# A change to a kernel

A Trainium2 kernel in raw Bass. Each change is traced through the code before it is run; then its result is given, and at the end why.

## The inputs

From the reference program:

~~~python
kernel_name = 'mk_flamingo_gated_d2_seqx_r4_1784e0'
~~~

The reference program's inputs, by name, type and shape:

~~~text
x: float32 [4, 512, 512]
itok_BxS_13_99985: int32 [4, 512]
ctx_2048: float32 [4, 512, 512]
g_xattn: float32 [2]
g_ffn: float32 [2]
L0_ffn_w_gate: float32 [2048, 512]
L0_ffn_w_up: float32 [2048, 512]
L0_ffn_w_down: float32 [512, 2048]
L1_xattn_gamma: float32 []
L1_ffn_gate_w: float32 [512, 64]
L1_ffn_bias: float32 [64]
L1_ffn_w_gate: float32 [64, 512, 192]
L1_ffn_w_up: float32 [64, 512, 192]
L1_ffn_w_down: float32 [64, 192, 512]
L1_ffn_ws_gate: float32 [512, 192]
L1_ffn_ws_up: float32 [512, 192]
L1_ffn_ws_down: float32 [192, 512]
~~~

## The kernel

This version passes the check below. Parts that the changes do not touch are left out, as marked.

~~~python
from contextlib import ExitStack, contextmanager
import numpy as np
import concourse.bass as bass
from concourse import mybir
F32 = mybir.dt.float32
BF16 = mybir.dt.bfloat16
FP8 = mybir.dt.float8e4
F32R = mybir.dt.float32r
I32 = mybir.dt.int32
I16 = mybir.dt.int16
ALU = mybir.AluOpType
ACT = mybir.ActivationFunctionType
AX = mybir.AxisListType
P = 128
D = 512
B, S = 4, 512
T = B * S
NT = T // P
KD = D // P
# ... lines 20 to 34 left out
HEADS = 8
DH = D // HEADS
# ... lines 37 to 41 left out
FR = F1 - P
ARENA_COLS = 14 * 1024
ROWS = T + CAP
RW = D + E1
def need(eng, sem, value):
    if isinstance(value, int) and value <= 0:
        return
    eng.wait_ge(sem, value)
def stand(eng):
    eng.nop(nofuse=True)
class Steps:
    def __init__(self, eng, sem, done=0):
        self.eng, self.sem, self.fixed = eng, sem, done
        self.turn, self.per = None, 0
    def link(self, ins, plain=False):
        ins.then_inc(self.sem, 1)
        self.fixed += 1
        self.eng.wait_ge(self.sem, self.fixed if self.turn is None else self.turn * self.per + self.fixed)
        if plain:
            stand(self.eng)
        return ins
    @contextmanager
    def loop(self, count, per):
        start = self.fixed
        with self.eng.Fori(0, count) as turn:
            self.turn, self.per = turn, per
            yield turn
            self.turn = None
        assert self.fixed - start == per, (self.fixed - start, per)
        self.fixed = start + count * per
def build(nc, x, ids, ctx, g_xattn, g_ffn, w_gate, w_up, w_down, gamma, gate_w, bias,
          ew_gate, ew_up, ew_down, sw_gate, sw_up, sw_down, out):
    x_v = x.rearrange("b (r p) d -> p (b r) d", p=P)
    ctx_v = ctx.rearrange("b (r p) d -> p (b r) d", p=P)
# ... lines 76 to 79 left out
    with ExitStack() as st:
        def sb(name, shape, dt=F32):
            return st.enter_context(nc.sbuf_tensor(name, shape, dt))
        def sem(name):
            return st.enter_context(nc.semaphore(name))
        chains = {}
        def steps(eng, name):
            if name not in chains:
                chains[name] = Steps(eng, sem(f"{name}_steps"))
            chains[name].eng = eng
            return chains[name]
        X = sb("X", [P, NT, D])
        CT = sb("CT", [P, B, KD, S])
        SLAB = sb("SLAB", [P, 48 * 256])
        XNT = sb("XNT", [P, KD, T])
        ident = sb("ident", [P, P])
# ... lines 96 to 100 left out
        tgate = sb("tgate", [P, 8])
        gam = sb("gam", [P, 1])
        stats = sb("stats", [P, NT, 6])
        mv = sb("mv", [P, NT, 2])
        rstd = sb("rstd", [P, NT])
# ... lines 106 to 108 left out
        place = ExitStack()
        whole = [place.enter_context(nc.sbuf_tensor("ARENA", [P, ARENA_COLS], F32))]
        used = [0]
        def arena(cols, dt=F32):
            a = whole[0][:, used[0]:used[0] + cols]
            used[0] += cols
            assert used[0] <= whole[0].shape[1], used[0]
            return a if dt is F32 else a.bitcast(dt)
# ... lines 117 to 120 left out
        def bank(n, m=1):
            return PS[:, 512 * n:512 * (n + m)]
# ... lines 123 to 150 left out
        with nc.Block() as block:
            @block.sync
            def _(sp):
                sp.dma_start(idi[0:NT, :], ids_v).then_inc(ids_in, 16)
                sp.dma_start(gates[:, 0:2], g_xattn.rearrange("(a n) -> a n", a=1).to_broadcast([P, 2])).then_inc(g_in, 16)
                sp.dma_start(gates[:, 2:4], g_ffn.rearrange("(a n) -> a n", a=1).to_broadcast([P, 2])).then_inc(g_in, 16)
                sp.dma_start(gam[:, :], gamma.rearrange("(a n) -> a n", a=1).to_broadcast([P, 1])).then_inc(g_in, 16)
                for g in range(4):
                    sp.dma_start(X[:, 4 * g:4 * g + 4, :], x_v[:, 4 * g:4 * g + 4, :]).then_inc(x_in[g], 16)
                for r in range(4):
                    sp.dma_start(cbuf[:, r, :], ctx_v[:, r, :]).then_inc(c_in[r], 16)
                with sp.Fori(1, B) as b:
                    for r in range(4):
                        sp.wait_ge(c_turned, b * 4 + (r - 3))
                        sp.dma_start(cbuf[:, r, :], ctx_v[:, bass.ds(b * 4 + r, 1), :]
                                     .rearrange("p a d -> p (a d)")).then_inc(c_in[r], 16)
            @block.gpsimd
            def _(pool):
# ... lines 169 to 183 left out
                def deviations(g):
# ... lines 185 to 187 left out
                    pool.tensor_tensor(rstd[:, four], rstd[:, four], neg_half[:, 0:1].to_broadcast([P, 4]), ALU.pow).then_inc(rstd_ready, 1)
# ... lines 189 to 207 left out
            def _(dve):
# ... lines 209 to 258 left out
                def normal_four(g):
                    dve.wait_ge(rstd_ready, g + 1)
                    for i in range(4 * g, 4 * g + 4):
                        need(dve, scattered[i % 8], 16 * (i // 8))
                        dve.tensor_scalar(hbuf[:, i % 8, :], X[:, i, :], mv[:, i, 0:1], rstd[:, i:i + 1],
                                          ALU.subtract, ALU.mult).then_inc(h_ready, 1)
# ... lines 265 to 284 left out
            def _(pe):
                pe.wait_ge(made, 1)
                pe.wait_ge(idf_ready, 1)
                pe.transpose(bank(0)[:, 0:NT], idf[0:NT, :], ident[0:NT, 0:NT]).then_inc(id_turned, 1)
# ... lines 289 to 305 left out
            def _(act):
                own = steps(act, "act")
                act.wait_ge(g_in, 48)
                own.link(act.activation(tgate[:, 0:4], gates[:, :], ACT.Tanh))
                own.link(act.activation(tgate[:, 4:5], tgate[:, 1:2], ACT.Copy, scale=gam[:, 0:1]))
                own.link(act.activation(tgate[:, 5:6], tgate[:, 2:3], ACT.Copy, scale=float(4 ** A_SHIFT)))
                with act.Fori(0, B) as b:
                    for r in range(4):
                        act.wait_ge(c_turned, b * 4 + (r + 1))
                        act.activation(CT[:, bass.ds(b, 1), :, r * P:(r + 1) * P].rearrange("p a k s -> p (a k) s"),
                                       bank(4 + r % 2).rearrange("p (k s) -> p k s", k=KD), ACT.Copy).then_inc(ct_out, 1)
# ... lines 317 to 353 left out
        def one(v, i):
            if isinstance(i, int):
                return v[:, i, :]
            return v[:, bass.ds(i, 1), :].rearrange("p a d -> p (a d)")
        def live(i, shift, low=0, high=NT):
            return not isinstance(i, int) or low <= i + shift < high
        def walk(eng, step, first, pairs, last):
            for j in range(first):
                step(j, j % 2)
            with eng.Fori(0, pairs) as turn:
                for par in range(2):
                    step(turn * 2 + (first + par), par)
            for j in range(first + 2 * pairs, last):
                step(j, j % 2)
        with nc.Block() as block:
            @block.sync
            def _(sp):
                def load_h(j, r):
                    sp.dma_start(hin[:, r, :], one(slot_in_v, j)).then_inc(h_in[r], 16)
                def load_w(n, par, c=None, r=None):
                    need(sp, wy_ready, n - 1)
                    sp.dma_start(wraw[:, par, 0:D], one(w_gate_v, n)).then_inc(w_in[par], 16)
                    sp.dma_start(wraw[:, par, D:2 * D], one(w_up_v, n)).then_inc(w_in[par], 16)
                    src = w_down_v[:, n // 4, n % 4, :] if c is None else \
                        w_down_v[:, bass.ds(c, 1), r, :].rearrange("p a d -> p (a d)")
                    sp.dma_start(wraw[:, par, 2 * D:3 * D], src).then_inc(w_in[par], 16)
                def store_y(j, par):
                    sp.wait_ge(y_out, j + 1)
                    sp.dma_start(one(slot_out_v, j), ysb[:, par, :]).then_inc(y_stored[par], 16)
# ... lines 383 to 417 left out
            def _(pe):
# ... lines 419 to 458 left out
                def step(j, par, r, count=None):
                    e_now, e_next = expert(j), expert(j + 1)
                    if not isinstance(j, int):
                        pe.wait_ge(h_in[r], count)
                    turn_h(j + 1, r)
                    turn_a(j, par)
                    z(j + 1, 1 - par, e_next)
                    y(j, par, e_now)
                    if not isinstance(j, int) or j < NT:
                        turn_w(j)
# ... lines 469 to 479 left out
            def _(act):
                def ht(j, par):
                    act.wait_ge(h_turned, j + 1)
                    need(act, z_done, j - 1)
                    act.activation(hT[:, par, :], bank(0), ACT.Copy).then_inc(ht_out, 1)
# ... lines 485 to 488 left out
                def at(j, par):
                    act.wait_ge(a_turned, j + 1)
                    need(act, y_done, j - 1)
                    act.activation(aT[:, par, :], bank(1), ACT.Copy).then_inc(at_out, 1)
                def y(j, par):
                    act.wait_ge(y_done, j + 1)
                    act.activation(ysb[:, par, :], bank(4 + par), ACT.Copy).then_inc(y_out, 1)
                def weights(n, c, r):
                    act.wait_ge(wq_turned, n + 1)
                    src = bank(6, 2).bitcast(BF16).rearrange("p (m k s) -> p m k s", m=4, k=KD)
                    cols = bass.ds(n * P, P) if not isinstance(n, int) else slice(n * P, n * P + P)
                    act.activation(WGT[:, :, cols], src[:, 0], ACT.Copy)
                    act.activation(WUT[:, :, cols], src[:, 1], ACT.Copy)
                    part = bass.ds(c * 4, 4) if not isinstance(c, int) else slice(4 * c, 4 * c + 4)
                    act.activation(WDT[:, part, r * P:(r + 1) * P], src[:, 2], ACT.Copy).then_inc(wq_out, 1)
                def step(j, q, turn=None):
                    par = q % 2
                    if live(j, 1, high=SLOTS):
                        ht(j + 1, 1 - par)
                    at(j, par)
                    if turn is not None:
                        weights(j - 1, turn if q else turn - 1, (q + 3) % 4)
                    elif 0 < j <= NT:
                        weights(j - 1, (j - 1) // 4, (j - 1) % 4)
                    if live(j, 1, high=SLOTS):
                        silu(j + 1, 1 - par)
                    if turn is None:
                        need(act, y_stored[par], 16 * (j // 2))
                    else:
                        act.wait_ge(y_stored[par], turn * 32 + 16 * (q // 2))
                    y(j, par)
# ... lines 520 to 529 left out
            def _(dve):
# ... lines 531 to 535 left out
                def scales(n, r, count=None):
# ... lines 537 to 540 left out
                    dve.tensor_scalar(winv[:, r, :].bitcast(I16), wm[:, r, :].bitcast(I16), -1.0, float(254 << 7),
                                      ALU.mult, ALU.add).then_inc(winv_ready, 1)
# ... lines 543 to 557 left out
                def step(j, q, count=None):
                    if live(j, 2):
                        scales(j + 2, (q + 2) % 4, count)
                    if live(j, 1):
                        sizes(j + 1, (q + 1) % 4)
                    if live(j, 0):
                        rounded_back(j, q % 4)
                    if live(j, 1, high=SLOTS):
                        product(j + 1, (q + 1) % 2)
# ... lines 567 to 578 left out
            def _(pool):
                def normal(n, r):
                    par = r % 2
                    pool.wait_ge(winv_ready, n + 1)
                    need(pool, wu_ready, n - 1)
                    stand(pool)
                    pool.tensor_tensor(blocks(wy[:, par, :]), blocks(wraw[:, par, :]), spread(winv[:, r, :]), ALU.mult).then_inc(wy_ready, 1)
                def push(n, par):
# ... lines 587 to 589 left out
                    pool.tensor_tensor(wu[:, par, :], ws[:, par, :], wy[:, par, :], ALU.add).then_inc(wu_ready, 1)
                def step(j, q):
                    if live(j, 2):
                        normal(j + 2, (q + 2) % 4)
                    if live(j, 1):
                        push(j + 1, (q + 1) % 2)
# ... lines 596 to 632 left out
        def part(a, i):
            return a[:, i:i + 1] if isinstance(i, int) else a[:, bass.ds(i, 1)]
        def flat(a, i, c):
            return a[:, i, c:c + 1] if isinstance(i, int) else a[:, bass.ds(i, 1), c:c + 1].rearrange("p a d -> p (a d)")
# ... lines 637 to 641 left out
        with nc.Block() as block:
            @block.gpsimd
            def _(pool):
# ... lines 645 to 670 left out
                def gather_four(g):
                    for i in range(4 * g, 4 * g + 4):
                        if g:
                            pool.wait_ge(yg_in[i % 4], 16 * g)
                        pool.indirect_dma_start(yg[:, i, :], None, slot_out,
                                                bass.IndirectOffsetOnAxis(ap=slot[:, i:i + 1], axis=0)).then_inc(yg_in[i % 4], 16)
# ... lines 677 to 682 left out
                def step(i, par):
                    if live(i, -1):
                        back_i(i - 1, 1, 1 - par)
                    if live(i, 1):
                        back_h(i + 1, 1 - par)
                    if live(i, 2):
                        deviation(i + 2, par)
                    if live(i, 0):
                        normal_i(i, 0, par)
                    if live(i, 2):
                        normal_h(i + 2)
                    if live(i, 0):
                        back_i(i, 0, par)
                        normal_i(i, 1, par)
# ... lines 697 to 706 left out
            def _(dve):
                own = steps(dve, "dve")
                def enter(i, r, count):
# ... lines 710 to 712 left out
                    own.link(dve.scalar_tensor_tensor(out=one(X, i), in0=one(yg, i), scalar=tgate[:, 0:1], in1=one(X, i),
                                                      op0=ALU.mult, op1=ALU.add), plain=True)
                    own.link(dve.bn_stats(st1[:, par, :], one(X, i)), plain=True)
                    dve.bn_aggr(mv1[:, par, :], st1[:, par, :]).then_inc(x1_ready, 1)
                def measure_h(i, par):
# ... lines 718 to 720 left out
                    own.link(dve.tensor_scalar(hn, one(X, i), mv1[:, par, 0:1], rs1[:, par:par + 1], ALU.subtract, ALU.mult))
                    own.link(dve.tensor_reduce(hmax, blocks(hn), AX.X, ALU.max, apply_absolute_value=True))
                    own.link(dve.tensor_scalar(hm[:, par, :].bitcast(I32), hmax.bitcast(I32), EXP_MASK, None, ALU.bitwise_and))
                    dve.tensor_scalar(hinv.bitcast(I32), hm[:, par, :].bitcast(I32), -1.0, MX_INV, ALU.mult, ALU.add).then_inc(hinv_ready, 1)
                def cast_h(i):
                    dve.wait_ge(hy_ready, i + 1)
                    need(dve, qh_ready, i)
                    stand(dve)
# ... lines 729 to 735 left out
                def measure_i(i, h, par):
# ... lines 737 to 739 left out
                    own.link(dve.tensor_reduce(imax, blocks(inter[:, par, h, :]), AX.X, ALU.max, apply_absolute_value=True))
                    own.link(dve.tensor_scalar(im[:, par, h, :].bitcast(I32), imax.bitcast(I32), EXP_MASK, None, ALU.bitwise_and))
                    dve.tensor_scalar(iinv[:, h, :].bitcast(I32), im[:, par, h, :].bitcast(I32), -1.0, MX_INV,
                                      ALU.mult, ALU.add).then_inc(iinv_ready, 1)
                def cast_i(i, h):
                    dve.wait_ge(iy_ready, i * 2 + (h + 1))
                    need(dve, iq_ready, i * 2 + (h - 1))
                    stand(dve)
                    dve.tensor_scalar(ic[:, h, :], iy[:, h, :], A_TOP, -A_TOP, ALU.min, ALU.max, saturate=False).then_inc(ic_ready, 1)
                def leave(i):
                    dve.wait_ge(down_done, i + 1)
                    own.link(dve.scalar_tensor_tensor(out=one(X, i), in0=bank(7), scalar=tgate[:, 5:6], in1=one(X, i),
                                                      op0=ALU.mult, op1=ALU.add), plain=True)
                    dve.bn_stats(one(stats, i), one(X, i)).then_inc(x2_ready, 1)
# ... lines 754 to 757 left out
                def step(i, par, r=None, count=None):
# ... lines 759 to 763 left out
                    if live(i, -2):
                        leave(i - 2)
# ... lines 766 to 780 left out
                with own.loop((NT - 4) // 4, 4 * 10) as turn:
# ... lines 782 to 785 left out
            @block.tensor
            def _(pe):
# ... lines 788 to 816 left out
                def step(i, par):
                    if live(i, 0):
                        gate_up(i, 0, par)
                        gate_up(i, 1, par)
                    if live(i, -1):
                        turn_i(i - 1, 0, 1 - par)
                    if live(i, 0):
                        gate_up(i, 2, par)
                        gate_up(i, 3, par)
                    if live(i, -1):
                        turn_i(i - 1, 1, 1 - par)
                    if live(i, 1):
                        turn_h(i + 1, 1 - par)
                    if live(i, -1):
                        down(i - 1)
                turn_h(0, 0)
                walk(pe, step, 2, (NT - 4) // 2, NT + 1)
            @block.scalar
            def _(act):
                def qt(i, par):
                    act.wait_ge(qh_turned, i + 1)
                    need(act, gu_done, i * 4 - 4)
                    act.activation(QT[:, par, :], bank(4).bitcast(BF16)[:, 0:D], ACT.Copy).then_inc(qt_out, 1)
                def silu(i, c):
                    act.wait_ge(gu_done, i * 4 + (c + 1))
                    need(act, inter_ready, i * 4 + (c - 1))
                    act.activation(gsil[:, c % 2, :], bank(c % 2), ACT.Silu, scale=float(2 ** A_SHIFT)).then_inc(gsil_ready, 1)
                def it(i, h):
                    act.wait_ge(it_turned, i * 2 + (h + 1))
                    need(act, down_done, i)
                    act.activation(IT[:, HI * h:HI * (h + 1)], bank(5 + h).bitcast(BF16), ACT.Copy).then_inc(it_out, 1)
                def step(i, par):
                    if live(i, 0):
                        silu(i, 0)
                        silu(i, 1)
                    if live(i, -1):
                        it(i - 1, 0)
                    if live(i, 0):
                        silu(i, 2)
                        silu(i, 3)
                    if live(i, 1):
                        qt(i + 1, 1 - par)
                    if live(i, -1):
# ... lines 860 to 892 stand in the diff
        ewd = [s[:, 2 * KD * F1:EW].rearrange("p (m d) -> p m d", m=2) for s in slabs]
        ew_gate_v = ew_gate.rearrange("e (p k) f -> p e (k f)", p=P)
        ew_up_v = ew_up.rearrange("e (p k) f -> p e (k f)", p=P)
        ew_down_v = ew_down.rearrange("e f d -> f e d")
        def hidden_product(pe, places, gate_up, part, rhs):
            for k in range(KD):
                for n in ((0,), (0, 1), (1,))[part]:
                    cols, dst = (slice(P, F1), places[part][n * FR:(n + 1) * FR]) if part == 1 else (slice(0, P), places[part])
                    last = pe.matmul(dst, gate_up[:, n, k, cols], rhs(k), start=(k == 0), stop=(k == KD - 1))
            return last
        def load_expert(sp, e, r):
            sp.dma_start(slabs[r][:, 0:KD * F1], one(ew_gate_v, e)).then_inc(ew_in[r], 16)
            sp.dma_start(slabs[r][:, KD * F1:2 * KD * F1], one(ew_up_v, e)).then_inc(ew_in[r], 16)
            sp.dma_start(ewd[r][:, 0, :], one(ew_down_v[0:P], e)).then_inc(ew_in[r], 16)
            sp.dma_start(ewd[r][0:FR, 1, :], one(ew_down_v[P:F1], e)).then_inc(ew_in[r], 16)
# ... lines 908 to 925 stand in the diff
                def deviations(tiles):
                    own.link(pool.tensor_scalar(rstd[:, tiles], mv[:, tiles, 1], EPS, None, ALU.add))
# ... lines 928 to 1135 stand in the diff
        sw_in, bias_in, zero2_set, spare_stored = sem("sw_in"), sem("bias_in"), sem("zero2_set"), sem("spare_stored")
        lg_done, lg_out, lg_turned, score_ready = sem("lg_done"), sem("lg_out"), sem("lg_turned"), sem("score_ready")
        rw_ready, rw_stored, key_ready, key_turned, key_out = (
            sem(n) for n in ("rw_ready", "rw_stored", "key_ready", "key_turned", "key_out"))
        list_ready, list_turned, idx_ready, iota2_set = sem("list_ready"), sem("list_turned"), sem("idx_ready"), sem("iota2_set")
        sgu_done, ssil_ready, ub_ready, hs_ready, sd_done, sh_ready, acc_ready = (
            sem(n) for n in ("sgu_done", "ssil_ready", "ub_ready", "hs_ready", "sd_done", "sh_ready", "acc_ready"))
        acc_stored = [sem(f"acc_stored{r}") for r in range(2)]
        place.close()
        place = st.enter_context(ExitStack())
        whole[0] = place.enter_context(nc.sbuf_tensor("ARENA5", [P, ARENA_COLS], F32))
        BIG = 1e30
        used[0] = 0
        NE = NT * E1
        wsgu = arena(2 * KD * F1).rearrange("p (n k f) -> p n k f", n=2, k=KD)
# ... lines 1151 to 1171 left out
        ct_flat = CT[:, :, :, :].rearrange("p b k s -> p (b k s)")
# ... lines 1173 to 1184 left out
        with nc.Block() as block:
            @block.sync
            def _(sp):
                sp.dma_start(gw, gate_w.rearrange("(p k) e -> p k e", k=KD)).then_inc(bias_in, 16)
                sp.dma_start(biasb, bias.rearrange("(a n) -> a n", a=1).to_broadcast([P, E1])).then_inc(bias_in, 16)
# ... lines 1190 to 1202 left out
                with sp.Fori(0, NT // 2) as turn:
                    for r in range(2):
                        sp.wait_ge(acc_ready, turn * 2 + (r + 1))
                        sp.dma_start(one(out_v, turn * 2 + r), accb[:, r, :]).then_inc(acc_stored[r], 16)
# ... lines 1207 to 1212 left out
            @block.gpsimd
            def _(pool):
                own = steps(pool, "pool")
# ... lines 1216 to 1220 left out
                for g in range(4):
                    four = slice(4 * g, 4 * g + 4)
                    pool.wait_ge(stats3_ready, g + 1)
                    own.link(pool.tensor_scalar(rstd[:, four], mv[:, four, 1], EPS, None, ALU.add))
                    pool.tensor_tensor(rstd[:, four], rstd[:, four], neg_half[:, 0:1].to_broadcast([P, 4]), ALU.pow).then_inc(rstd3_ready, 1)
                pool.wait_ge(spare_stored, 32)
                def chunk(g):
                    for m in range(2):
# ... lines 1229 to 1231 left out
                        rows_m = slice(0, (P, FR)[m])
                        pool.tensor_tensor(hs[rows_m, m, :], ssil[rows_m, m, :], ub[rows_m, m, :], ALU.mult).then_inc(hs_ready, 1)
                    for n in range(4):
# ... lines 1235 to 1237 left out
                        pool.tensor_tensor(accb[:, n % 2, :], one(X, i), sh[:, n % 2, :], ALU.add).then_inc(acc_ready, 1)
                chunk(0)
                with pool.Fori(1, GCH) as g:
                    chunk(g)
            @block.vector
            def _(dve):
                own = steps(dve, "dve")
                for i in range(NT):
                    last = dve.bn_aggr(mv[:, i, :], stats[:, i, :])
                    if i % 4 == 3:
                        last.then_inc(stats3_ready, 1)
                for i in range(NT):
# ... lines 1250 to 1254 left out
                    dve.tensor_scalar(xnb[:, i % 8, :], X[:, i, :], mv[:, i, 0:1], rstd[:, i:i + 1],
                                      ALU.subtract, ALU.mult).then_inc(xn_ready, 1)
                dve.wait_ge(bias_in, 32)
                def route(h):
                    first, count = NT // 2 * h, NT // 2
                    tiles = slice(first, first + count)
                    dve.wait_ge(score_ready, h + 1)
                    own.link(dve.tensor_tensor(sc_b[:, tiles], scores_sb[:, tiles], biasb.unsqueeze(1).to_broadcast([P, count, E1]), ALU.add))
# ... lines 1263 to 1265 left out
                    own.link(dve.tensor_reduce(g1, by_group, AX.X, ALU.max))
                    own.link(dve.tensor_tensor(tmp_group, by_group, spread(g1, PERG), ALU.is_equal))
                    own.link(dve.tensor_reduce(g2, tmp_group, AX.X, ALU.add))
                    own.link(dve.scalar_tensor_tensor(out=tmp_group, in0=tmp_group, scalar=-BIG, in1=by_group,
                                                      op0=ALU.mult, op1=ALU.add))
                    own.link(dve.tensor_reduce(g3, tmp_group, AX.X, ALU.max))
                    own.link(dve.tensor_scalar(g2, g2, 1.5, None, ALU.is_ge))
                    own.link(dve.tensor_tensor(g4, g1, g2, ALU.mult))
                    own.link(dve.tensor_scalar(g2, g2, -1.0, BIG, ALU.add, ALU.mult))
                    own.link(dve.tensor_tensor(g4, g4, g2, ALU.add))
                    own.link(dve.tensor_tensor(g3, g3, g4, ALU.max))
                    own.link(dve.memset(gext[:, tiles], BIG))
                    own.link(dve.tensor_tensor(gext[:, tiles, 0:GROUPS], gsm[:, 0, tiles], gsm[:, 2, tiles], ALU.add))
# ... lines 1279 to 1325 left out
            def _(pe):
# ... lines 1327 to 1397 left out
                pe.transpose(bank(3)[0:CAP, 0:E1], lists, ident[0:E1, 0:E1]).then_inc(list_turned, 1)
            @block.scalar
            def _(act):
                def columns_out(g):
                    for i in range(4 * g, 4 * g + 4):
                        act.wait_ge(xn_turned, i + 1)
                        act.activation(XNT[:, :, i * P:(i + 1) * P], bank(i % 2).rearrange("p (k s) -> p k s", k=KD), ACT.Copy).then_inc(xnt_out, 1)
                def logits_out(t):
                    act.wait_ge(lg_done, t + 1)
                    act.activation(lgb[:, t, :], bank(2), ACT.Copy).then_inc(lg_out, 1)
# ... lines 1408 to 1420 left out
                def shared_hidden(g, halves=(0, 1)):
                    for m in halves:
                        act.wait_ge(sgu_done, 2 * g + m + 1)
                        need(act, hs_ready, 2 * g)
                        if m == 0:
                            act.activation(ssil[:, 0, :], bank(0), ACT.Silu).then_inc(ssil_ready, 1)
                            act.activation(ub[:, 0, :], bank(1), ACT.Copy).then_inc(ub_ready, 1)
                        else:
                            act.activation(ssil[0:FR, 1, :], bank(6)[0:FR, :], ACT.Silu).then_inc(ssil_ready, 1)
                            act.activation(ub[0:FR, 1, :], bank(6)[FR:2 * FR, :], ACT.Copy).then_inc(ub_ready, 1)
                def shared_out(g):
                    for n in range(4):
# ... lines 1433 to 1435 left out
                        act.activation(sh[:, n % 2, :], bank(4 + i % 2), ACT.Copy, scale=tgate[:, 3:4]).then_inc(sh_ready, 1)
                def keys_out(h):
                    act.wait_ge(key_turned, h + 1)
                    act.activation(keys[:, h * T // 2:(h + 1) * T // 2], bank(2, 2)[0:E1, :], ACT.Copy).then_inc(key_out, 1)
# ... lines 1440 to 1464 left out
        with nc.Block() as block:
            @block.sync
            def _(sp):
                with sp.Fori(1, E1 // 4) as turn:
                    for r in range(4):
                        sp.wait_ge(y6_done, turn * 4 + (r - 3))
                        load_expert(sp, turn * 4 + r, r)
            @block.gpsimd
            def _(pool):
                def gather(e, r):
# ... lines 1475 to 1477 left out
                    pool.tensor_copy(cur[0:CAP, r:r + 1], part(idx[0:CAP, :], e)).then_inc(cur_ready, 1)
                    pool.wait_ge(cur_ready, gather_count(e))
                    stand(pool)
                    pool.indirect_dma_start(xg[0:CAP, r, :], None, rows,
                                            bass.IndirectOffsetOnAxis(ap=cur[0:CAP, r:r + 1], axis=0)).then_inc(g_in6[r], 16)
                def gather_count(e):
                    return e + 1 if isinstance(e, int) and e < 4 else e * 2 - 3
                def add(e, r):
                    need(pool, added, e * 16)
                    stand(pool)
                    pool.tensor_copy(cur[0:CAP, 4 + r:5 + r], part(idx[0:CAP, :], e)).then_inc(cur_ready, 1)
# ... lines 1489 to 1491 left out
                    pool.indirect_dma_start(out, bass.IndirectOffsetOnAxis(ap=cur[0:CAP, 4 + r:5 + r], axis=0),
                                            ob[0:CAP, r, :], None, compute_op=ALU.add).then_inc(added, 16)
# ... lines 1494 to 1508 left out
            def _(pe):
# ... lines 1510 to 1551 left out
            def _(act):
                def bt(e, par):
                    act.wait_ge(row_turned, e + 1)
                    need(act, gu6_done, e - 1)
                    act.activation(bT[:, par].rearrange("p k c -> p (k c)"), bank(par)[:, 0:KD * CAP], ACT.Copy).then_inc(bt_out, 1)
                def silu6(e, par):
# ... lines 1558 to 1560 left out
                    act.activation(uc[0:FR, par, :], bank(2 + par)[FR:2 * FR, CAP:2 * CAP], ACT.Copy).then_inc(sil6_ready, 1)
                def step(e, par):
                    bt(e + 2, par)
                    silu6(e + 1, 1 - par)
# ... lines 1565 to 1570 left out
            def _(dve):
# ... lines 1572 to 1620 left out
~~~

## The check

Each version is built for the chip and then run in the instruction-level simulator with its race detector on. The run must end, and the outputs must be finite and agree with the reference within bounds. A version can fail by a data race, a semaphore race, a deadlock, NaN or inf, wrong values, a read of memory that it has not written, or a refusal by the build. The simulator fills memory that was never written with NaN and refuses most reads of bytes that still belong to an earlier tile.

## Change 1, to the kernel above

~~~diff
--- before.py
+++ after.py
@@ -860,33 +860,30 @@
                         it(i - 1, 1)
                 qt(0, 0)
                 walk(act, step, 2, (NT - 4) // 2, NT + 1)
-        k_in = [sem(f"k_in{r}") for r in range(2)]
-        k_high_ready, k_low_ready, q_high_ready, q_low_ready = (
-            sem(n) for n in ("k_high_ready", "k_low_ready", "q_high_ready", "q_low_ready"))
-        stats2_ready, rstd2_ready, s_done, max_ready, e_ready, rec_ready, p_ready = (
-            sem(n) for n in ("stats2_ready", "rstd2_ready", "s_done", "max_ready", "e_ready", "rec_ready", "p_ready"))
-        p_turned, pt_out, vt_ready, pv_done, x3_ready = (
-            sem(n) for n in ("p_turned", "pt_out", "vt_ready", "pv_done", "x3_ready"))
+        k_in = [sem(f"k_in{r}") for r in range(4)]
+        stats2_ready, rstd2_ready, q_ready, s_done, max_ready, e_ready, rec_ready = (
+            sem(n) for n in ("stats2_ready", "rstd2_ready", "q_ready", "s_done", "max_ready", "e_ready", "rec_ready"))
+        p_turned, pt0_out, pt1_out, rec_spread, rec_out = (
+            sem(n) for n in ("p_turned", "pt0_out", "pt1_out", "rec_spread", "rec_out"))
+        pv_done, pv_scaled, x_added, x3_ready = (sem(n) for n in ("pv_done", "pv_scaled", "x_added", "x3_ready"))
         ew_in = [sem(f"ew_in{r}") for r in range(4)]
-        pp_ready = sem("pp_ready")
         place.close()
         place = ExitStack()
-        rounded = place.enter_context(nc.sbuf_tensor("ROUNDED", [P, 12 * D], F32R))
-        whole[0] = place.enter_context(nc.sbuf_tensor("ARENA4", [P, ARENA_COLS - 12 * D], F32))
+        whole[0] = place.enter_context(nc.sbuf_tensor("ARENA4", [P, ARENA_COLS], F32))
         used[0] = 0
-        k_high, k_low = (rounded[:, n * 4 * D:(n + 1) * 4 * D].rearrange("p (r h d) -> p r h d", r=2, h=2) for n in range(2))
-        q = rounded[:, 8 * D:12 * D].rearrange("p (h r d) -> p h r d", h=2, r=2)
-        k_raw = arena(4 * D).rearrange("p (r h d) -> p r h d", r=2, h=2)
-        qn = arena(D)
-        prob = arena(8 * D).rearrange("p (v c d) -> p v c d", v=4, c=2)
+        keys4 = arena(4 * D).rearrange("p (r d) -> p r d", r=4)
+        qn = arena(2 * D).rearrange("p (r d) -> p r d", r=2)
+        prob = arena(8 * D).rearrange("p (r h d) -> p r h d", r=4, h=2)
         PT = [[xnt_flat[:, (2 * h + r) * 4 * D:(2 * h + r + 1) * 4 * D].rearrange("p (k d) -> p k d", k=KD) for r in range(2)]
               for h in range(2)]
-        VT = arena(2 * D).rearrange("p (r k s) -> p r k s", r=2, k=KD)
-        nmax = arena(8).rearrange("p (v c) -> p v c", c=2)
-        esum = arena(8).rearrange("p (v c) -> p v c", c=2)
-        rec = arena(8).rearrange("p (v c) -> p v c", c=2)
-        ctx_h = ctx.rearrange("b (r h p) d -> p (b r) h d", h=2, p=DH)
+        nmax = arena(8).rearrange("p (r h) -> p r h", h=2)
+        esum = arena(16).rearrange("p (r h c) -> p r h c", r=2, h=2)
+        rec = arena(16).rearrange("p (r h c) -> p r h c", r=2, h=2)
+        rec_sb = arena(2 * D).rearrange("p (r d) -> p r d", r=2)
+        pv_sb = arena(2 * D).rearrange("p (r d) -> p r d", r=2)
         SCALE = 1.0 / DH ** 0.5
+        CH = D // P
+        STEPS4 = NT * CH
         EW = 2 * KD * F1 + 2 * D
         slabs = [SLAB[:, EW * r:EW * (r + 1)] for r in range(4)]
         ewgu = [s[:, 0:2 * KD * F1].rearrange("p (n k f) -> p n k f", n=2, k=KD) for s in slabs]
@@ -908,18 +905,13 @@
         with nc.Block() as block:
             @block.sync
             def _(sp):
-                def load_k(i, par):
-                    src = ctx_h[:, i] if isinstance(i, int) else ctx_h[:, bass.ds(i, 1)].rearrange("p a h d -> p (a h) d")
-                    for half in range(2):
-                        sp.dma_start(k_raw[half * DH:half * DH + DH, par], src).then_inc(k_in[par], 16)
-                load_k(0, 0)
-                load_k(1, 1)
+                for i in range(4):
+                    sp.dma_start(keys4[:, i, :], ctx_v[:, i, :]).then_inc(k_in[i], 16)
                 for r in range(4):
                     load_expert(sp, r, r)
-                with sp.Fori(1, NT // 2) as turn:
-                    for par in range(2):
-                        sp.wait_ge(k_low_ready, turn * 2 + (par - 1))
-                        load_k(turn * 2 + par, par)
+                for i in range(4, NT):
+                    sp.wait_ge(s_done, CH * (i - 3))
+                    sp.dma_start(keys4[:, i % 4, :], ctx_v[:, i, :]).then_inc(k_in[i % 4], 16)
             @block.gpsimd
             def _(pool):
                 own = steps(pool, "pool")
@@ -928,208 +920,144 @@
                     own.link(pool.tensor_tensor(rstd[:, tiles], rstd[:, tiles],
                                                 neg_half[:, 0:1].to_broadcast([P, tiles.stop - tiles.start]), ALU.pow))
                     pool.tensor_scalar(rstd[:, tiles], rstd[:, tiles], SCALE, None, ALU.mult).then_inc(rstd2_ready, 1)
-                def low_keys(i, par):
-                    pool.wait_ge(k_high_ready, i + 1)
-                    pool.tensor_tensor(k_low[:, par], k_raw[:, par], k_high[:, par].bitcast(F32), ALU.subtract).then_inc(k_low_ready, 1)
-                def low_queries(i, par):
-                    if isinstance(i, int) and i == 1:
-                        pool.wait_ge(rstd2_ready, 2)
-                    else:
-                        pool.wait_ge(pp_ready, i * 2 - 2)
-                    pool.wait_ge(q_high_ready, i + 1)
-                    for h in range(2):
-                        own_h, other = slice(h * DH, h * DH + DH), slice((1 - h) * DH, (1 - h) * DH + DH)
-                        pool.tensor_tensor(q[other, h, par, :], qn[own_h, :], q[own_h, h, par, :].bitcast(F32),
-                                           ALU.subtract).then_inc(q_low_ready, 1)
-                        pool.wait_ge(q_low_ready, i * 2 + (h + 1))
-                def normal(i, v):
-                    pool.wait_ge(rec_ready, i * 4 + (v + 1))
-                    stand(pool)
-                    for c in range(2):
-                        last = pool.tensor_tensor(prob[:, v, c, :], prob[:, v, c, :], rec[:, v, c:c + 1].to_broadcast([P, D]), ALU.mult)
-                    last.then_inc(pp_ready, 1)
-                def step(i, par):
-                    if live(i, -1):
-                        normal(i - 1, 3)
-                    if live(i, 1):
-                        low_queries(i + 1, 1 - par)
-                    if live(i, 0):
-                        normal(i, 1)
-                    if live(i, 1, low=2):
-                        low_keys(i + 1, 1 - par)
                 pool.wait_ge(stats2_ready, 1)
                 deviations(slice(0, 4))
-                low_keys(0, 0)
-                low_keys(1, 1)
                 pool.wait_ge(stats2_ready, 2)
                 deviations(slice(4, NT))
-                walk(pool, step, 2, (NT - 4) // 2, NT + 1)
+                for i in range(NT):
+                    pool.wait_ge(pv_scaled, i + 1)
+                    pool.tensor_tensor(X[:, i, :], X[:, i, :], pv_sb[:, i % 2, :], ALU.add).then_inc(x_added, 1)
             @block.vector
             def _(dve):
-                own = steps(dve, "dve")
                 for i in range(NT):
                     last = dve.bn_aggr(mv[:, i, :], stats[:, i, :])
                     if i in (3, NT - 1):
                         last.then_inc(stats2_ready, 1)
-                def high_keys(i, par):
-                    dve.wait_ge(k_in[par], i * 16 + (16 if par else 32) if not isinstance(i, int) else 32 * (i // 2 + 1))
-                    need(dve, s_done, i * 4 - 4)
-                    dve.tensor_scalar(k_high[:, par], k_raw[:, par], 1.0, None, ALU.mult).then_inc(k_high_ready, 1)
-                def queries(i, par):
-                    need(dve, q_low_ready, i * 2)
-                    own.link(dve.tensor_scalar(qn, one(X, i), flat(mv, i, 0), part(rstd, i), ALU.subtract, ALU.mult))
-                    need(dve, s_done, i * 4 - 4)
+                def queries(i):
+                    dve.wait_ge(rstd2_ready, 1 if i < 4 else 2)
+                    need(dve, s_done, CH * (i - 1))
+                    dve.tensor_scalar(qn[:, i % 2, :], X[:, i, :], mv[:, i, 0:1], rstd[:, i:i + 1],
+                                      ALU.subtract, ALU.mult).then_inc(q_ready, 1)
+                def largest(s):
+                    dve.wait_ge(s_done, s + 1)
+                    need(dve, e_ready, s - 3)
+                    dve.tensor_reduce(nmax[:, s % 4, :], bank(2 * (s % 2), 2).rearrange("p (h d) -> p h d", h=2), AX.X, ALU.max,
+                                      negate=True).then_inc(max_ready, 1)
+                def inverse(i):
+                    dve.wait_ge(e_ready, CH * i + CH)
+                    need(dve, rec_spread, i - 1)
+                    dve.reciprocal(rec[:, i % 2].rearrange("p h c -> p (h c)"),
+                                   esum[:, i % 2].rearrange("p h c -> p (h c)")).then_inc(rec_ready, 1)
+                def pt1(s):
+                    i, c = s // CH, s % CH
+                    dve.wait_ge(p_turned, 2 * s + 2)
+                    if c == 0:
+                        need(dve, pv_done, i - 1)
+                    dve.tensor_copy(PT[1][i % 2][:, :, c * P:(c + 1) * P],
+                                    bank(5).rearrange("p (k d) -> p k d", k=KD)).then_inc(pt1_out, 1)
+                def scaled(i):
+                    dve.wait_ge(pv_done, i + 1)
+                    dve.wait_ge(rec_out, i + 1)
+                    need(dve, x_added, i - 1)
+                    dve.tensor_tensor(pv_sb[:, i % 2, :], rec_sb[:, i % 2, :], bank(6 + i % 2), ALU.mult).then_inc(pv_scaled, 1)
+                def measured(i):
+                    dve.wait_ge(x_added, i + 1)
+                    dve.bn_stats(stats[:, i, :], X[:, i, :]).then_inc(x3_ready, 1)
+                queries(0)
+                for s in range(STEPS4 + 8):
+                    i, c = s // CH, s % CH
+                    if s < STEPS4:
+                        if c == 1 and i + 1 < NT:
+                            queries(i + 1)
+                        largest(s)
+                    if 2 <= s < STEPS4 + 2:
+                        pt1(s - 2)
+                    if c == 0 and 1 <= i <= NT:
+                        inverse(i - 1)
+                    if c == 2 and i >= 2 and i - 2 < NT:
+                        scaled(i - 2)
+                    if c == 3 and i >= 2 and i - 2 < NT:
+                        measured(i - 2)
+            @block.tensor
+            def _(pe):
+                def scores(s):
+                    i, c = s // CH, s % CH
+                    if c == 0:
+                        pe.wait_ge(k_in[i % 4], 16 * (i // 4) + 16)
+                        pe.wait_ge(q_ready, i + 1)
+                    need(pe, e_ready, s - 1)
                     for h in range(2):
                         rows_h = slice(h * DH, h * DH + DH)
-                        last = dve.tensor_scalar(q[rows_h, h, par, :], qn[rows_h, :], 1.0, None, ALU.mult)
-                    last.then_inc(q_high_ready, 1)
-                def largest(i, v):
-                    dve.wait_ge(s_done, i * 4 + (v + 1))
-                    dve.tensor_reduce(nmax[:, v, :], bank(2 * (v % 2), 2).rearrange("p (c d) -> p c d", c=2), AX.X, ALU.max,
-                                      negate=True).then_inc(max_ready, 1)
-                def inverse(i, v):
-                    dve.wait_ge(e_ready, i * 4 + (v + 1))
-                    dve.reciprocal(rec[:, v, :], esum[:, v, :]).then_inc(rec_ready, 1)
-                    if v % 2 == 0:
-                        dve.wait_ge(rec_ready, i * 4 + (v + 1))
-                        for c in range(2):
-                            last = dve.tensor_scalar(prob[:, v, c, :], prob[:, v, c, :], rec[:, v, c:c + 1], None, ALU.mult)
-                        last.then_inc(p_ready, 1)
-                def leave(i):
-                    dve.wait_ge(pv_done, i + 1)
-                    own.link(dve.scalar_tensor_tensor(out=one(X, i), in0=bank(6), scalar=tgate[:, 4:5], in1=one(X, i),
-                                                      op0=ALU.mult, op1=ALU.add), plain=True)
-                    dve.bn_stats(one(stats, i), one(X, i)).then_inc(x3_ready, 1)
-                def step(i, par):
-                    if live(i, 1):
-                        queries(i + 1, 1 - par)
-                    if live(i, -1):
-                        inverse(i - 1, 3)
-                    if live(i, 0):
-                        largest(i, 0)
-                        largest(i, 1)
-                        inverse(i, 0)
-                    if live(i, -2):
-                        leave(i - 2)
-                    if live(i, 0):
-                        largest(i, 2)
-                        inverse(i, 1)
-                    if live(i, 1, low=2):
-                        high_keys(i + 1, 1 - par)
-                    if live(i, 0):
-                        largest(i, 3)
-                        inverse(i, 2)
-                high_keys(0, 0)
-                high_keys(1, 1)
-                dve.wait_ge(rstd2_ready, 1)
-                queries(0, 0)
-                dve.wait_ge(q_high_ready, 1)
-                for h in range(2):
-                    own_h, other = slice(h * DH, h * DH + DH), slice((1 - h) * DH, (1 - h) * DH + DH)
-                    dve.tensor_tensor(q[other, h, 0, :], qn[own_h, :], q[own_h, h, 0, :].bitcast(F32),
-                                      ALU.subtract).then_inc(q_low_ready, 1)
-                step(0, 0)
-                step(1, 1)
-                dve.wait_ge(rstd2_ready, 2)
-                with own.loop((NT - 4) // 2, 2 * 2) as turn:
-                    for par in range(2):
-                        step(turn * 2 + (par + 2), par)
-                for i in range(NT - 2, NT + 2):
-                    step(i, i % 2)
-            @block.tensor
-            def _(pe):
-                def scores(i, v, par):
-                    need(pe, e_ready, i * 4 + (v - 1))
-                    for c in range(2):
-                        col = (v % 2) * 2 + c
-                        for n, keys_part in enumerate((k_high, k_low)):
-                            last = pe.matmul(bank(2 * (v % 2) + c), q[:, v // 2, par, col * P:(col + 1) * P],
-                                             keys_part[:, par, v // 2, :], start=(n == 0), stop=(n == 1))
+                        last = pe.matmul(bank(2 * (s % 2) + h), qn[rows_h, i % 2, c * P:(c + 1) * P], keys4[rows_h, i % 4, :],
+                                         start=True, stop=True)
                     last.then_inc(s_done, 1)
-                def turn_p(i, v):
-                    if v % 2 == 0:
-                        pe.wait_ge(p_ready, i * 2 + (v // 2 + 1))
-                    else:
-                        pe.wait_ge(pp_ready, i * 2 + (v // 2 + 1))
-                    need(pe, pt_out, i * 4 + v)
-                    for k in range(KD):
-                        for c in range(2):
-                            at = bank(4, 2)[:, (2 * k + c) * P:(2 * k + c + 1) * P]
-                            last = pe.transpose(at, prob[:, v, c, k * P:(k + 1) * P], ident[:, :])
-                    last.then_inc(p_turned, 1)
-                def values(i, par, half):
-                    if half == 0:
-                        pe.wait_ge(pt_out, i * 4 + 4)
-                        pe.wait_ge(vt_ready, i + 1)
-                        need(pe, x3_ready, i)
-                    for k in range(2 * half, 2 * half + 2):
+                def turn_p(s):
+                    pe.wait_ge(e_ready, s + 1)
+                    for h, out_before in enumerate((pt0_out, pt1_out)):
+                        need(pe, out_before, s)
+                        if h == 0:
+                            need(pe, rec_out, (s + 2 - 3) // CH)
+                        for k in range(KD):
+                            last = pe.transpose(bank(4 + h)[:, k * P:(k + 1) * P], prob[:, s % 4, h, k * P:(k + 1) * P], ident[:, :])
+                        last.then_inc(p_turned, 1)
+                def spread_rec(i):
+                    pe.wait_ge(rec_ready, i + 1)
+                    pe.wait_ge(pt0_out, CH * (i + 1) + 1)
+                    for c in range(CH):
                         for h in range(2):
-                            last = pe.matmul(bank(6)[h * DH:h * DH + DH, :], VT[:, par, k, h * DH:h * DH + DH], PT[h][par][:, k, :],
-                                             start=(k == 0), stop=(k == KD - 1))
-                    if half == 1:
+                            last = pe.matmul(bank(4)[h * DH:h * DH + DH, c * P:(c + 1) * P],
+                                             rec[:, i % 2, h, c:c + 1].to_broadcast([P, DH]), ident[:, :], start=True, stop=True)
+                    last.then_inc(rec_spread, 1)
+                def values(i, k):
+                    if k == 0:
+                        pe.wait_ge(pt0_out, CH * i + CH)
+                        pe.wait_ge(pt1_out, CH * i + CH)
+                        need(pe, pv_scaled, i - 1)
+                    b, r = i // 4, i % 4
+                    for h in range(2):
+                        last = pe.matmul(bank(6 + i % 2)[h * DH:h * DH + DH, :], CT[:, b, k, r * P + h * DH:r * P + h * DH + DH],
+                                         PT[h][i % 2][:, k, :], start=(k == 0), stop=(k == KD - 1))
+                    if k == KD - 1:
                         last.then_inc(pv_done, 1)
-                def step(i, par):
-                    if live(i, 0):
-                        pe.wait_ge(k_low_ready, i + 1)
-                        pe.wait_ge(q_low_ready, i * 2 + 2)
-                        scores(i, 0, par)
-                        scores(i, 1, par)
-                    if live(i, -1):
-                        turn_p(i - 1, 2)
-                        turn_p(i - 1, 3)
-                    if live(i, 0):
-                        scores(i, 2, par)
-                        turn_p(i, 0)
-                    if live(i, -1):
-                        values(i - 1, 1 - par, 0)
-                    if live(i, 0):
-                        scores(i, 3, par)
-                    if live(i, -1):
-                        values(i - 1, 1 - par, 1)
-                    if live(i, 0):
-                        turn_p(i, 1)
-                walk(pe, step, 2, (NT - 4) // 2, NT + 1)
+                for s in range(STEPS4 + 6):
+                    if s < STEPS4:
+                        scores(s)
+                    if 2 <= s < STEPS4 + 2:
+                        turn_p(s - 2)
+                    if s >= 6:
+                        values((s - 6) // CH, (s - 6) % CH)
+                    if s % CH == 2 and s >= CH:
+                        spread_rec(s // CH - 1)
             @block.scalar
             def _(act):
-                def exps(i, v):
-                    act.wait_ge(max_ready, i * 4 + (v + 1))
-                    need(act, p_turned, i * 4 + (v - 3))
-                    for c in range(2):
-                        last = act.activation(prob[:, v, c, :], bank(2 * (v % 2) + c), ACT.Exp, bias=nmax[:, v, c:c + 1],
-                                              accum_out=esum[:, v, c:c + 1])
+                def exps(s):
+                    i, c = s // CH, s % CH
+                    act.wait_ge(max_ready, s + 1)
+                    need(act, p_turned, 2 * (s - 4) + 2)
+                    if c == 0:
+                        need(act, rec_ready, i - 1)
+                    for h in range(2):
+                        last = act.activation(prob[:, s % 4, h, :], bank(2 * (s % 2) + h), ACT.Exp, bias=nmax[:, s % 4, h:h + 1],
+                                              accum_out=esum[:, i % 2, h, c:c + 1])
                     last.then_inc(e_ready, 1)
-                def pt(i, v, par):
-                    act.wait_ge(p_turned, i * 4 + (v + 1))
-                    if v == 0:
+                def pt0(s):
+                    i, c = s // CH, s % CH
+                    act.wait_ge(p_turned, 2 * s + 1)
+                    if c == 0:
                         need(act, pv_done, i - 1)
-                    cols = slice((v % 2) * 2 * P, (v % 2) * 2 * P + 2 * P)
-                    act.activation(PT[v // 2][par][:, :, cols], bank(4, 2).rearrange("p (k d) -> p k d", k=KD), ACT.Copy).then_inc(pt_out, 1)
-                def vt(i, b, r):
-                    need(act, pv_done, i - 1)
-                    src = CT[:, b, :, r * P:(r + 1) * P] if isinstance(b, int) else \
-                        CT[:, bass.ds(b, 1), :, r * P:(r + 1) * P].rearrange("p a k s -> p (a k) s")
-                    act.activation(VT[:, r % 2], src, ACT.Copy).then_inc(vt_ready, 1)
-                def step(i, b, r):
-                    if live(i, -1):
-                        pt(i - 1, 2, 1 - r % 2)
-                    if live(i, 0):
-                        exps(i, 0)
-                    if live(i, -1):
-                        pt(i - 1, 3, 1 - r % 2)
-                    if live(i, 0):
-                        exps(i, 1)
-                        vt(i, b, r)
-                        pt(i, 0, r % 2)
-                        exps(i, 2)
-                        exps(i, 3)
-                        pt(i, 1, r % 2)
-                step(0, 0, 0)
-                step(1, 0, 1)
-                with act.Fori(0, 3) as b:
-                    for n in range(4):
-                        step(b * 4 + (n + 2), b if n < 2 else b + 1, (n + 2) % 4)
-                for i in range(NT - 2, NT + 1):
-                    step(i, i // 4, i % 4)
+                    act.activation(PT[0][i % 2][:, :, c * P:(c + 1) * P], bank(4).rearrange("p (k d) -> p k d", k=KD),
+                                   ACT.Copy).then_inc(pt0_out, 1)
+                def rec_rows(i):
+                    act.wait_ge(rec_spread, i + 1)
+                    need(act, pv_scaled, i - 1)
+                    act.activation(rec_sb[:, i % 2, :], bank(4), ACT.Copy, scale=tgate[:, 4:5]).then_inc(rec_out, 1)
+                for s in range(STEPS4 + 4):
+                    if s % CH == 3 and s >= CH:
+                        rec_rows(s // CH - 1)
+                    if 2 <= s < STEPS4 + 2:
+                        pt0(s - 2)
+                    if s < STEPS4:
+                        exps(s)
         stats3_ready, rstd3_ready, xn_ready, xn_turned, xnt_out = (
             sem(n) for n in ("stats3_ready", "rstd3_ready", "xn_ready", "xn_turned", "xnt_out"))
         xn_stored = [sem(f"xn_stored{r}") for r in range(4)]
~~~

### Trace

1. Inventory of the diff, in order.
 - Semaphores: `k_in` grows to four; high/low and `pp_ready` names go; `q_ready`, `pt0_out`, `pt1_out`, `rec_spread`, `rec_out`, `pv_scaled` and `x_added` arrive.
 - Arena: the F32R tensor `rounded` goes; `keys4`, `qn`, `prob`, `nmax`, `esum`, `rec`, `rec_sb` and `pv_sb` are carved from one ARENA4; `CH`, `STEPS4` are set.
 - Sync queue: key loads into four slots.
 - Pool: low parts and normalisation go; additions into X remain.
 - Vector: `queries`, `largest`, `inverse`, `pt1`, `scaled`, `measured`.
 - Tensor: `scores` (banks 0-3), `turn_p` (banks 4, 5), `spread_rec` (bank 4), `values` (banks 6, 7).
 - Scalar: `exps`, `pt0`, `rec_rows`.

2. Constants and space. T = 4*512 = 2048, NT = 16, KD = 4, `CH = D // P` = 4, `STEPS4 = NT * CH` = 64. Arena use is 2048 + 1024 + 4096 + 8 + 16 + 16 + 1024 + 1024 = 9256 columns out of 14336. ARENA4 takes exactly what the two old tensors took together, so space is closed.

3. Keys. Are slots overwritten too early? `sp.wait_ge(s_done, CH * (i - 3))`: i = 4 waits 4, which is tile 0's four score steps; i = 15 waits 48, tile 11's last. PE waits `k_in[i % 4]` at 16, 32, 48, 64, and each slot has one load in flight because the next load waits for the previous slot's scores. The full 16 per DMA is what the Trainium skill's DMA page requires before the data counts as landed. Closed.

4. Queries. `queries(i)` writes `qn[:, i % 2, :]` after `s_done >= 4(i-1)`, which covers tile i-2. `rstd` comes under `rstd2_ready` 1 or 2; Pool started after the `bn_aggr` increments, so `mv` is ordered as well. Score operands `qn[rows_h...]` and `keys4[rows_h...]` share partitions 0-63 or 64-127, are both fp32 in SBUF, and write [128, 512] outputs into separate banks. That removes the need for the high/low split. Closed.

5. Score banks. Step s uses banks 2(s%2) and the next one. `need(pe, e_ready, s - 1)` at s = 2 waits 1, meaning `exps(0)` has read them, and `exps` itself waits for `largest`. The scalar engine and vector engine thus read one after another. `nmax` slot s%4 is rewritten after `e_ready >= s-3`, i.e. after exps(s-4). `prob` slot s%4 waits for `p_turned >= 2(s-4)+2`. `esum[i%2]` waits `rec_ready >= i-1`, tile i-2's inverse. All are exact.

6. Transposes and copies. `turn_p(s)` waits `pt0_out >= s` for bank 4 and `pt1_out >= s` for bank 5. `p_turned` reaches 2s+1 and 2s+2, matching `pt0` and `pt1`. PT slots wait for `pv_done >= i-1`. Does bank 4's second use, the reciprocal rows, clash? `need(pe, rec_out, (s - 1) // CH)`: turn_p(5) waits 1, so rows of tile 0 are evacuated; turn_p(4) waits 0 and precedes `spread_rec(0)`. Closed for the middle.

7. Start-up of the first tiles. PE s = 6 runs scores(6), turn_p(4), values(0, 0), then `spread_rec(0)`, which waits `rec_ready >= 1` (vector s = 4) and `pt0_out >= 5`. Scalar at s = 6 issues pt0(4), the fifth increment, with no wait on the spread. Then scalar s = 7 runs `rec_rows(0)`. This proceeds. A middle trip: s = 34 gives i = 7, wait 33; turn_p(32) ran just before and pt0(32) supplies 33. This also proceeds.

8. Last trip of the same wait. PE loops `for s in range(STEPS4 + 6)`, s = 0..69. At s = 66, `s % CH == 2 and s >= CH` holds, so `spread_rec(66 // 4 - 1)` = `spread_rec(15)`. Its line `pe.wait_ge(pt0_out, CH * (i + 1) + 1)` asks for 4*16 + 1 = 65. What supplies `pt0_out`? Only `pt0`, called `if 2 <= s < STEPS4 + 2`, s = 2..65, so pt0(0)..pt0(63): 64 increments. At PE s = 66 the condition for `turn_p` is also false, so no 65th transpose exists either. The scalar queue has no other increment of `pt0_out`, and the name is new in this phase, so no earlier count is carried. The wait for 65 can never be met.

9. Consequences. PE stays at `spread_rec(15)`. `rec_spread` stops at 15, so `rec_rows(15)` (scalar s = 67) waits for 16 for ever. Vector `scaled(15)` at s = 70 waits `rec_out >= 16`, and Pool waits `pv_scaled >= 16`. Is the count perhaps closed by an off-by-one in `i`? For s = 62, i = 14, the wait is 61 and pt0(60) gives 61; the indexing is right, and only the final tile lacks a successor step. The finding stands on every schedule.

10. Remaining places that might fail first. `values` writes bank 6 + i%2 after `pv_scaled >= i-1`; the two heads write partitions 0-63 and 64-127 in different quadrants, so by the Trainium skill's PSUM page the clearing of one does not touch the other. `spread_rec` writes single start/stop products, with nothing accumulating to lose. Its product is rec summed against the identity, giving rec along the columns for all DH rows; `rec[...].to_broadcast([P, DH])` is a step-0 SBUF stationary read with dim 0 intact. `rec` reuse waits `rec_spread >= i-1`.

11. Outputs of the phase. `pv_sb[i%2]` waits `x_added >= i-1`; `rec_sb[i%2]` waits `pv_scaled >= i-1`. Pool reads only SBUF in its add. `measured(i)` waits `x_added >= i+1`, so `bn_stats` sees the sum. No unordered pair appears, and no operand is visibly illegal.

12. Weighing. No earlier race, NaN source or build fault is visible; the unsatisfiable wait for 65 against a maximum of 64 is certain and lies before the phase can end. The forecast is a hang of the tensor queue at the last tile's reciprocal spread.

Verdict before the run: it deadlocks (chance of passing: 3 in 100).

### Result

The version deadlocked.

~~~text
DeadlockException: Deadlock detected!
simulate(): machine quiescent with 41 timeline(s) still parked — deadlock:
  The program has branches, so an instruction said to be still to come may never run.
  Core 0: PE is stuck at I-6390 (Matmult, 
~~~

## Trying a fix

Step 8 found this fault: PE, parked at I-6390 (`Matmult`, where the message is cut), fits the first product of `spread_rec(15)`, held for 65 against 64 increments. The repair must cap that wait at `STEPS4`, which still covers bank 4's last evacuation.

~~~diff
--- before.py
+++ after.py
@@ -1003,5 +1003,5 @@
                 def spread_rec(i):
                     pe.wait_ge(rec_ready, i + 1)
-                    pe.wait_ge(pt0_out, CH * (i + 1) + 1)
+                    pe.wait_ge(pt0_out, min(CH * (i + 1) + 1, STEPS4))
                     for c in range(CH):
                         for h in range(2):
~~~

Tiles 0 to 14 keep their counts; tile 15 waits for 64, which `pt0(63)` supplies, and no later transpose writes bank 4. Then `rec_rows(15)`, `scaled(15)`, the last Pool addition and `measured(15)` each find their counts. The cap adds no space and no increment. What remains is a fault the hang hid: a race or wrong values in the last tile or in the following phases, whose left-out lines cannot be checked. Chance of passing: 88 in 100.

The patched version passed the check.

The run confirms the cause: with the wait capped at 64 the last spread starts and every later count is met; the patched version was not run on a chip. It cures the fault, since `pt0(63)` is the last reader of bank 4 before `spread_rec(15)` writes it, and gives up no overlap and no part of the change. It is not bank 4's last evacuation, as the try calls it: `rec_rows(15)` reads the bank once more, after the spread, under its own wait on `rec_spread`. One more increment of `pt0_out` on the scalar queue, after `pt0(63)` and before `rec_rows(15)`, would also have met the wait; behind `rec_rows(15)` it would itself wait for the spread.

## Why change 1 failed

The rule, from the code's arithmetic, is that a wait must not exceed all the increments its semaphore can get.

Before the change no reciprocal rows went through bank 4: `prob` was normalised ahead of its transposes, and the largest wait on `pt_out`, `i * 4 + 4`, came to exactly the count that `pt` supplied.

A chip would hang too: the Trainium skill's page on hangs lists unsatisfiable semaphore waits as a cause. That chip run was not run.

The trace in hindsight. The forecast was right. Step 8 decided it; the recount agrees, as do steps 7 and 9 on the earlier tiles.

Step 1 is false in "additions into X remain": Pool added nothing to X in this phase before, and the old sum was the vector engine's `leave`.

Step 9 is false in the park it gives: "waits `rec_out >= 16`". `scaled(15)` first meets `dve.wait_ge(pv_done, i + 1)`, which needs 16 while `pv_done` stands at 15, because `values(15, 3)` lies behind the stuck spread.

The pass of the patched version supports the closures of steps 3 to 7, 10 and 11 in the simulator. No second fault was named.

To carry over. When a software-pipelined loop waits for the next item's first increment, compute that wait for the last item and compare it with all the increments the semaphore can get while that wait holds its queue.
